# Moving two of the three contraction blocks of the setup product W1·W2ᵀ (with the bias column) from fp32 to split float32r matmuls, with operand parts held in borrowed buffers

A Trainium2 kernel in raw Bass, reviewed for correctness before it was run.

## The reference

~~~python
import numpy as np
import jax
import jax.numpy as jnp
def _softmax(x, axis=-1):
    return jax.nn.softmax(x, axis=axis)
def _gelu(x):
    return jax.nn.gelu(x, approximate=True)
def _silu(x):
    return jax.nn.silu(x)
def _sigmoid(x):
    return jax.nn.sigmoid(x)
def _layernorm(x, axis=-1, eps=1e-05):
    m = jnp.mean(x, axis=axis, keepdims=True)
    v = jnp.var(x, axis=axis, keepdims=True)
    return (x - m) / jnp.sqrt(v + eps)
def _scatter_add(tgt, idx, src, axis=0):
    return tgt.at[idx].add(src)
def _segment_sum(src, seg, n):
    return jax.ops.segment_sum(src, seg, n)
kernel_name = 'mk_adj_resnorm_d1_adj_r2_e5d22d'
def setup_inputs(seed: int=0):
    np.random.seed(seed)
    _w = jnp.asarray
    def _rec_inputs():
        import jax
        import jax.numpy as jnp
        _gk = jax.random.key(seed)
        x = 0.0002141 + 1 * jax.random.normal(jax.random.fold_in(_gk, 1), (128, 64, 384), jnp.float32)
        _a = jax.random.bernoulli(jax.random.fold_in(_gk, 2), 0.125, (128, 64, 64))
        _a = jnp.logical_or(_a, jnp.swapaxes(_a, -1, -2))
        _a = jnp.logical_or(_a, jnp.eye(64, dtype=bool))
        adj = _a.astype(jnp.int32)
        return (x, adj)
    x, adj = _rec_inputs()
    def _L0_gnn_setup():
        import jax, jax.numpy as jnp
        import numpy as np
        B, S, HID, DEP, DS, NTYPES = (8, 128, 384, 64, 384, 45)
        NEG = -1000000000.0
        key = jax.random.key(seed)
        ks = jax.random.split(key, 10)
        sc = lambda fan_in: 1.0 / np.sqrt(fan_in)
        return {'h': jax.random.normal(ks[0], (B, S, HID), dtype=jnp.float32), 'dep_type_matrix': jax.random.randint(ks[1], (B, S, S), 0, NTYPES), 'dep_emb_table': jax.random.normal(ks[2], (NTYPES, DEP), dtype=jnp.float32), 'W1_w': jax.random.normal(ks[3], (HID + DEP, DS), dtype=jnp.float32) * sc(HID + DEP), 'W1_b': jnp.zeros((DS,), dtype=jnp.float32), 'W2_w': jax.random.normal(ks[4], (HID + DEP, DS), dtype=jnp.float32) * sc(HID + DEP), 'W2_b': jnp.zeros((DS,), dtype=jnp.float32), 'gcn_w': jax.random.normal(ks[5], (HID, HID), dtype=jnp.float32) * sc(HID), 'gcn_b': jnp.zeros((HID,), dtype=jnp.float32), 'Wo_w': jax.random.normal(ks[6], (DS, HID), dtype=jnp.float32) * sc(DS), 'Wo_b': jnp.zeros((HID,), dtype=jnp.float32)}
    _L0_gnn_all = _L0_gnn_setup()
    _L0_gnn_in = {k: v for k, v in _L0_gnn_all.items() if k in ('dep_emb_table', 'W1_w', 'W1_b', 'W2_w', 'W2_b', 'gcn_w', 'gcn_b', 'Wo_w', 'Wo_b')}
    del _L0_gnn_all
    return {'x': x, 'adj': adj, 'L0_gnn_dep_emb_table': _L0_gnn_in['dep_emb_table'], 'L0_gnn_W1_w': _L0_gnn_in['W1_w'], 'L0_gnn_W1_b': _L0_gnn_in['W1_b'], 'L0_gnn_W2_w': _L0_gnn_in['W2_w'], 'L0_gnn_W2_b': _L0_gnn_in['W2_b'], 'L0_gnn_gcn_w': _L0_gnn_in['gcn_w'], 'L0_gnn_gcn_b': _L0_gnn_in['gcn_b'], 'L0_gnn_Wo_w': _L0_gnn_in['Wo_w'], 'L0_gnn_Wo_b': _L0_gnn_in['Wo_b']}
def reference(x, adj, L0_gnn_dep_emb_table, L0_gnn_W1_w, L0_gnn_W1_b, L0_gnn_W2_w, L0_gnn_W2_b, L0_gnn_gcn_w, L0_gnn_gcn_b, L0_gnn_Wo_w, L0_gnn_Wo_b):
    import jax
    import jax.numpy as jnp
    def _L0_gnn_ref(h, dep_type_matrix, dep_emb_table, W1_w, W1_b, W2_w, W2_b, gcn_w, gcn_b, Wo_w, Wo_b):
        import jax, jax.numpy as jnp
        import numpy as np
        B, S, HID, DEP, DS, NTYPES = (8, 128, 384, 64, 384, 45)
        NEG = -1000000000.0
        adj = dep_type_matrix != 0
        dep_emb = dep_emb_table[dep_type_matrix]
        hi_t = jnp.einsum('bid,de->bie', h, W1_w[:HID])[:, :, None, :] + jnp.einsum('bijd,de->bije', dep_emb, W1_w[HID:]) + W1_b
        hj_t = jnp.einsum('bjd,de->bje', h, W2_w[:HID])[:, None, :, :] + jnp.einsum('bijd,de->bije', dep_emb, W2_w[HID:]) + W2_b
        relevance = jnp.sum(hi_t * hj_t, axis=-1)
        masked = jnp.where(adj, relevance, NEG)
        A = jax.nn.softmax(masked, axis=2)
        h_syn = h
        for _ in range(1):
            aggregated = jnp.einsum('bij,bjd->bid', A, h_syn)
            h_syn = jax.nn.relu(aggregated @ gcn_w + gcn_b)
        return h_syn @ Wo_w + Wo_b
    x = _layernorm(x + _L0_gnn_ref(x, adj, L0_gnn_dep_emb_table, L0_gnn_W1_w, L0_gnn_W1_b, L0_gnn_W2_w, L0_gnn_W2_b, L0_gnn_gcn_w, L0_gnn_gcn_b, L0_gnn_Wo_w, L0_gnn_Wo_b), axis=-1)
    return x
_drawn_inputs = setup_inputs
def setup_inputs(seed=0):
    import zlib
    import numpy as np
    out = dict(_drawn_inputs(seed))
    spreads = {'L0_gnn_W1_b': (0.0, 0.1),
     'L0_gnn_W2_b': (0.0, 0.1),
     'L0_gnn_gcn_b': (0.0, 0.1),
     'L0_gnn_Wo_b': (0.0, 0.1)}
    factors = {}
    for name, (base, spread) in spreads.items():
        noise = np.random.default_rng([zlib.crc32(name.encode()), seed]).standard_normal(out[name].shape)
        drawn = base * np.exp(spread * noise) if base else spread * noise
        out[name] = jnp.asarray(drawn.astype(out[name].dtype))
    for name, factor in factors.items():
        out[name] = (out[name] * factor).astype(out[name].dtype)
    return out
~~~

## The kernel before

This version passed the check below.

Parts that the change does not touch are left out, as marked.

~~~python
from contextlib import ExitStack
import concourse.bass as bass
from concourse import mybir
F32 = mybir.dt.float32
F32R = mybir.dt.float32r
I32 = mybir.dt.int32
ALU = mybir.AluOpType
ACT = mybir.ActivationFunctionType
AX_X = mybir.AxisListType.X
AX_XY = mybir.AxisListType.XY
P = 128
SQUARE = 32
NEG = 1.0e9
EPS = 1e-5
WARM_UP = 384, 384, 192
SHARE = 256
def gnn_layernorm_kernel(nc, x, x_t, adj, adj_t, edge, biases, w1_t, w2_t, gcn_w, wo_w, wo_b, out):
    HID, TOKENS = x_t.shape
    NODES = adj.shape[2]
    EDIM, NTYPES = edge.shape[0], edge.shape[1] - 2 * HID
    C = HID // P
    PAIRS = 4
    GT = PAIRS * P
    GROUPS = TOKENS // GT
    HALVES = PAIRS // 2
    MIX = PAIRS * NODES
    LAST = GROUPS - 1
# ... lines 28 to 37 left out
    with ExitStack() as ctx:
        def sb(name, shape, dt=F32):
            return ctx.enter_context(nc.sbuf_tensor(name, shape, dt))
        def sem(name):
            return ctx.enter_context(nc.semaphore(name))
        xt_hi = sb("xt_hi", [P, 2, C, GT], F32R)
        xt_lo = sb("xt_lo", [P, 2, C, GT], F32R)
        wo_hi = sb("wo_hi", [P, C, HID], F32R)
        wo_lo = sb("wo_lo", [P, C, HID], F32R)
        z_hi = sb("z_hi", [P, C, GT], F32R)
        z_lo = sb("z_lo", [P, C, GT], F32R)
        sb("gap0", [P, 48])
        m_hi = sb("m_hi", [P, C, HID], F32R)
        m_lo = sb("m_lo", [P, C, HID], F32R)
        hs_hi = sb("hs_hi", [P, C, GT], F32R)
        hs_lo = sb("hs_lo", [P, C, GT], F32R)
        gcn_hi = sb("gcn_hi", [P, C, HID], F32R)
        gcn_lo = sb("gcn_lo", [P, C, HID], F32R)
        ident = sb("ident", [P, P])
        w1t_sb = sb("w1t_sb", [P, C, HID])
        w2t_sb = sb("w2t_sb", [P, C, HID + 1])
        edge_sb = sb("edge_sb", [2 * EDIM, NTYPES + HID])
        emb1_sb, emb2_sb = edge_sb[0:EDIM, 0:NTYPES], edge_sb[EDIM:2 * EDIM, 0:NTYPES]
        w1e_sb, w2e_sb = edge_sb[0:EDIM, NTYPES:], edge_sb[EDIM:2 * EDIM, NTYPES:]
        bias_sb = sb("bias_sb", [P, 3 * C])
        edge_pair = sb("edge_pair", [2 * EDIM, 2])
        b1_sb, b2_sb, gb_sb = (bias_sb[:, n * C:(n + 1) * C] for n in range(3))
        ngb_sb = sb("ngb_sb", [P, C])
        wob_sb = sb("wob_sb", [P, HID])
        gcn_sb = sb("gcn_sb", [P, C, HID])
        wo_sb = sb("wo_sb", [P, C, HID])
        c1_sb = sb("c1_sb", [P, C])
        c2_sb = sb("c2_sb", [P, C])
        c12_sb = sb("c12_sb", [P, C])
        r_sb = sb("r_sb", [P, C])
        k_sb = sb("k_sb", [P, 1])
        xt_sb = sb("xt_sb", [P, 2, C, GT])
        x_sb = sb("x_sb", [P, 2, PAIRS, HID])
        adj_sb = sb("adj_sb", [P, 2, PAIRS, NODES], I32)
# ... lines 77 to 102 left out
        all_max = sb("all_max", [1, 1])
        general = sb("general", [1, 1], I32)
        kinds = sb("kinds", [P, NTYPES], I32)
        ones = sb("ones", [P, 1])
        zero = sb("zero", [P, 1])
        c1_all = sb("c1_all", [P, C, NTYPES])
        c2_all = sb("c2_all", [P, C, NTYPES])
        c12_all = sb("c12_all", [P, C, NTYPES])
        u_all = sb("u_all", [P, C, NTYPES])
        r_all = sb("r_all", [P, C, NTYPES])
        k_all = sb("k_all", [P, NTYPES])
        xu_sb = sb("xu_sb", [P, NTYPES])
        xr_sb = sb("xr_sb", [P, NTYPES])
        onehot = sb("onehot", [P, NODES, NTYPES])
        pick_u = sb("pick_u", [P, NODES])
        pick_r = sb("pick_r", [P, P])
        edges = sb("edges", [P, NODES])
        u_sb = sb("u_sb", [P, C])
        u_diag = onehot[:].rearrange("p m t -> p (m t)")[:, PAIRS * HID:(PAIRS + 1) * HID]
        products = onehot[:].rearrange("p m t -> p (m t)")[:, 0:PAIRS * HID].rearrange("p (q d) -> p q d", d=HID)
        banks = ctx.enter_context(nc.psum_tensor("banks", [P, 8, 512], F32))
        bank = [banks[:, i, :] for i in range(8)]
        score = bank[0]
        SCORE0_BANK = bank[0], bank[7]
        GEMM_BANK = [bank[2], bank[3], bank[1]]
        PROJ_BANK = bank[4:7]
        PROJ1_BANK = bank[1:4]
        M_BANK = bank[4:7]
        U_BANK = bank[7]
        C_BANK = bank[3]
        C_WIDTH = 32
        WARM_BANK = bank[3]
        MIX_BANK = ((4, 4, 6), (5, 5, 7))
        BLOCKS = 0, 2, 1
        K_AT = C * NODES
        edge_loaded = [sem(f"edge_loaded{i}") for i in range(2)]
        emb_ready = sem("emb_ready")
        pair_zero = sem("pair_zero")
        bias_loaded = sem("bias_loaded")
        w12_loaded = [sem(f"w12_loaded{c}") for c in range(C)]
        gcn_loaded = sem("gcn_loaded")
        wob_loaded = sem("wob_loaded")
        wo_loaded = sem("wo_loaded")
        xt0_loaded = sem("xt0_loaded")
        xt_loaded = [sem(f"xt_loaded{i}") for i in range(2)]
        x_loaded = [sem(f"x_loaded{i}") for i in range(2)]
        y_loaded = [sem(f"y_loaded{i}") for i in range(2)]
        y_last_loaded = sem("y_last_loaded")
        adj_loaded = [sem(f"adj_loaded{i}") for i in range(2)]
        stored = [sem(f"stored{i}") for i in range(2)]
        max_zero = sem("max_zero")
        adjmax = sem("adjmax")
        rowmax_ready = sem("rowmax_ready")
        rowmax_mm = sem("rowmax_mm")
        allmax_ready = sem("allmax_ready")
        general_ready = sem("general_ready")
        ident_zero = sem("ident_zero")
        ident_ready = sem("ident_ready")
        warm_zero = sem("warm_zero")
        zero_column = sem("zero_column")
        attn_zero = sem("attn_zero")
        ones_ready = sem("ones_ready")
        c_mm = sem("c_mm")
        ngb_ready = sem("ngb_ready")
        c12_sb_ready = sem("c12_sb_ready")
        c2_ready = sem("c2_ready")
        c1_ready = sem("c1_ready")
        xt0_hi = sem("xt0_hi")
        xt0_lo = sem("xt0_lo")
        m_mm = sem("m_mm")
        m_hi_ready = sem("m_hi_ready")
        m_lo_ready = sem("m_lo_ready")
        rk_mm = sem("rk_mm")
        rk_ready = sem("rk_ready")
        gcn_hi_ready = sem("gcn_hi_ready")
        gcn_lo_ready = sem("gcn_lo_ready")
        u_mm = sem("u_mm")
        u_ready = sem("u_ready")
        u_sb_ready = sem("u_sb_ready")
        u_diag_ready = sem("u_diag_ready")
        wo_hi_ready = sem("wo_hi_ready")
        wo_lo_ready = sem("wo_lo_ready")
        xhi = sem("xhi")
        xlo = sem("xlo")
        negm = sem("negm")
        xb = sem("xb")
# ... lines 189 to 294 left out
        STORES = [HALVES * (GROUPS // 2), HALVES * (GROUPS // 2 - 1) + PAIRS + 1]
        block = ctx.enter_context(nc.Block())
        @block.sync
        def _(sp):
            def load_adj(g, slot):
                for e in range(2):
                    sp.dma_start(adj_sb[e * NODES:(e + 1) * NODES, slot], adj_rows[g][e]).then_inc(adj_loaded[slot], 16)
            sp.dma_start(w2t_sb[:, 0, 0:HID], w2_t[0:P]).then_inc(w12_loaded[0], 16)
            sp.dma_start(w2e_sb, edge[:, NTYPES + HID:]).then_inc(edge_loaded[1], 16)
            for slot in range(2):
                sp.sem_inc(stored[slot], 1)
            for c in range(1, C):
                sp.dma_start(w2t_sb[:, c, 0:HID], w2_t[c * P:(c + 1) * P]).then_inc(w12_loaded[c], 16)
            sp.dma_start(xt_sb[:, 0, :, 0:GT // 2], xt_cols[0][:, :, 0:GT // 2]).then_inc(xt0_loaded, 16)
            sp.dma_start(xt_sb[:, 0, :, GT // 2:GT], xt_cols[0][:, :, GT // 2:GT]).then_inc(xt_loaded[0], 16)
# ... lines 310 to 370 left out
        def _(pe):
            def three(acc, a_hi, a_lo, b_hi, b_lo, first, last):
                pe.matmul(acc, a_hi, b_hi, start=first, stop=False)
                pe.matmul(acc, a_hi, b_lo, start=False, stop=False)
                return pe.matmul(acc, a_lo, b_hi, start=False, stop=last)
            def proj(g, par, into=PROJ_BANK, parts=range(C * C)):
                for part in parts:
# ... lines 378 to 381 left out
                    if c == C - 1:
                        mm.then_inc(proj_mm, 1)
            def score_stage(g, par):
                pe.wait_ge(gt_ready, C * (g + 1))
                for n in range(PAIRS):
                    into = score
                    if static(g, 0):
                        into = SCORE0_BANK[n // HALVES]
                        if n == HALVES:
                            mm.then_inc(score_half, 1)
                            pe.wait_ge(u_ready, 1)
                    for c in range(C):
                        for e in range(2):
                            ts = slice(n * P + e * NODES, n * P + (e + 1) * NODES)
                            mm = pe.matmul(into[e * NODES:(e + 1) * NODES, n * NODES:(n + 1) * NODES],
                                           gt_sb[:, c, ts], xt_sb[:, par, c, ts], start=(c == 0), stop=(c == C - 1))
                mm.then_inc(score_mm, 1)
            def gemm(g):
                for f in range(C):
                    fs = slice(f * P, (f + 1) * P)
                    if static(g, LAST):
                        pe.wait_ge(added, PAIRS * (g - 1))
                    elif not (static(g, 0) or static(g, LAST - 1) and f == C - 1):
                        pe.wait_ge(added, PAIRS * (g - 1) + f + 2)
                    for n, c in enumerate(BLOCKS):
                        if f == 0:
                            pe.wait_ge(zlo, C * g + n + 1)
                        mm = three(gemm_bank(g)[f][:, 0:GT], gcn_hi[:, c, fs], gcn_lo[:, c, fs],
                                   z_hi[:, c, :], z_lo[:, c, :], n == 0, n == C - 1)
                    mm.then_inc(gemm_mm, 1)
            def mix(g, par):
                pe.wait_ge(at_ready, g + 1)
# ... lines 414 to 418 left out
                def pass_of(*streams):
                    for q in range(PAIRS):
                        for f, h in streams:
                            at = MIX * (f % 2)
                            rows = slice(h * NODES, (h + 1) * NODES)
                            for e in range(2):
                                mm = pe.matmul(
                                    bank[MIX_BANK[h][f]][e * NODES:(e + 1) * NODES, at + q * NODES:at + (q + 1) * NODES],
                                    x_sb[rows, par, q, f * P + e * NODES:f * P + (e + 1) * NODES],
                                    at_sb[rows, q * NODES:(q + 1) * NODES], start=True, stop=True)
                    return mm
                pass_of((0, 1), (0, 0))
                pass_of((1, 1), (1, 0)).then_inc(mix_part, 1)
                pass_of((2, 1), (2, 0)).then_inc(mix_mm, 1)
            def out(g, q):
# ... lines 434 to 438 left out
                    pe.wait_ge(hslo, C * (g + 1) + 1)
                elif q == PAIRS - 1 and before(g, LAST - 2):
                    pe.wait_ge(added, PAIRS * g + 1)
                ts = slice(q * P, (q + 1) * P)
                high, low = hs_home(g)
                for n, c in enumerate(BLOCKS):
                    mm = three(out_bank(g, q)[:, 0:HID], high[:, c, ts], low[:, c, ts], wo_hi[:, c, :], wo_lo[:, c, :],
                               n == 0, n == C - 1)
                mm.then_inc(out_mm, 1)
            def warm(n):
                pe.matmul(WARM_BANK[:, 0:n], zero[:].to_broadcast([P, P]), zero[:].to_broadcast([P, n]),
                          start=True, stop=True)
            pe.wait_ge(warm_zero, 1)
            for n in WARM_UP:
                warm(n)
            def m_stage(c):
                pe.wait_ge(w12_loaded[c], 32)
                for d in range(C):
                    mm = pe.matmul(M_BANK[d][:, 0:HID + 1], w1t_sb[:, c, d * P:(d + 1) * P], w2t_sb[:, c, :],
                                   start=(c == 0), stop=(c == C - 1))
                    if c == C - 1:
                        mm.then_inc(m_mm, 1)
            def r_stage(d):
                for c in range(C):
                    for e in range(2):
                        at = d * P + e * NODES
                        pe.matmul(score[e * NODES:(e + 1) * NODES, d * NODES:(d + 1) * NODES],
                                  w2t_sb[:, c, at:at + NODES], c1_sb[:, c:c + 1].to_broadcast([P, NODES]),
                                  start=(c == 0), stop=(c == C - 1))
            pe.wait_ge(zero_column, 1)
            m_stage(0)
            for n in range(2):
                pe.wait_ge(edge_loaded[n], 16)
            pe.wait_ge(emb_ready, 1)
            pair = edge_pair[:].rearrange("p (n o) -> p n o", o=1).to_broadcast([2 * EDIM, 2, C_WIDTH])
            for c in range(C):
                mm = pe.matmul(C_BANK[:, 2 * c * C_WIDTH:2 * (c + 1) * C_WIDTH], edge_sb[:, NTYPES + c * P:NTYPES + (c + 1) * P],
                               pair, start=True, stop=True)
            mm.then_inc(c_mm, 1)
            pe.wait_ge(c2_ready, 2)
            for d in range(C):
                for e in range(2):
                    at = d * P + e * NODES
                    pe.matmul(M_BANK[d][e * NODES:(e + 1) * NODES, HID:HID + 1], w1t_sb[:, 0, at:at + NODES],
                              c2_sb[:, 0:1], start=False, stop=False)
            m_stage(1)
            m_stage(2)
            pe.wait_ge(c1_ready, 1)
            for d in range(C):
                r_stage(d)
            pe.wait_ge(c12_sb_ready, 1)
            pe.wait_ge(ones_ready, 1)
            pe.matmul(score[:, K_AT:K_AT + C], ones[:].to_broadcast([P, P]), c12_sb[:],
                      start=True, stop=True).then_inc(rk_mm, 1)
            pe.wait_ge(m_lo_ready, C)
            pe.wait_ge(u_sb_ready, 1)
            pe.wait_ge(xt0_lo, C)
            pe.wait_ge(xlo, 1)
            proj(0, 0, PROJ_BANK, range(C))
            pe.wait_ge(u_diag_ready, 1)
            pe.matmul(U_BANK[:, 0:HID], ones[:].to_broadcast([P, P]), u_diag, start=True, stop=True).then_inc(u_mm, 1)
            proj(0, 0, PROJ_BANK, range(C, C * C))
            pe.wait_ge(xlo, 2)
            proj(1, 1, PROJ1_BANK, range(2))
            def body(g, par):
# ... lines 504 to 506 left out
                if static(g, 0):
                    proj(1, 1, PROJ1_BANK, range(2, C * C))
                    return
                if static(g, 1):
                    pe.wait_ge(gcn_lo_ready, 1)
                gemm(g - 1)
                if static(g, LAST):
# ... lines 514 to 520 left out
                    for q in range(PAIRS):
                        out(g, q)
                    return
                pe.wait_ge(xlo, g + 2)
                proj(g + 1, 1 - par)
# ... lines 526 to 533 left out
            with pe.If(is_general(pe)):
                for slot in range(2):
                    pe.wait_ge(stored[slot], 1 + 16 * STORES[slot])
                for n, w, emb in ((0, w1e_sb, emb1_sb), (1, w2e_sb, emb2_sb)):
                    for c in range(C):
                        mm = pe.matmul(bank[1 + n][:, c * NTYPES:(c + 1) * NTYPES], w[:, c * P:(c + 1) * P], emb,
                                       start=True, stop=True)
                mm.then_inc(c_all_mm, 1)
                pe.wait_ge(c_all_ready, 1)
                pe.wait_ge(c12_ready, 1)
                for n, (w, c_all) in enumerate(((w1t_sb, c2_all), (w2t_sb, c1_all))):
                    for f in range(C):
                        for c in range(C):
                            pe.matmul(bank[3 + n][:, f * NTYPES:(f + 1) * NTYPES], w[:, c, f * P:(f + 1) * P],
                                      c_all[:, c, :], start=(c == 0), stop=(c == C - 1))
                for c in range(C):
                    mm = pe.matmul(bank[5][:, 0:NTYPES], ones[:].to_broadcast([P, P]), c12_all[:, c, :],
                                   start=(c == 0), stop=(c == C - 1))
                mm.then_inc(tables_mm, 1)
                pe.wait_ge(tables_ready, 1)
                with pe.Fori(0, TOKENS // P) as n:
# ... lines 555 to 561 left out
                    for acc, table in ((bank[2][:, 0:HID], gcn_sb), (bank[3][:, 0:NTYPES], u_all),
                                       (bank[4][:, 0:NTYPES], r_all)):
                        for c in range(C):
                            mm = pe.matmul(acc, xt_sb[:, 0, c, 0:P], table[:, c, :],
                                           start=(c == 0), stop=(c == C - 1))
                    mm.then_inc(pair_x_mm, 1)
                    pe.wait_ge(pair_x_ready, n + 1)
                    for c in range(C):
                        pe.matmul(score[:, 0:P], gt_sb[:, c, 0:P], xt_sb[:, 0, c, 0:P], start=(c == 0), stop=False)
                    pe.wait_ge(pair_pick, 6 * n + 3)
                    pe.matmul(score[:, 0:P], pick_r[:], ident[:], start=False, stop=True).then_inc(pair_score_mm, 1)
                    pe.wait_ge(pair_attn, n + 1)
                    pe.transpose(score[:, P:2 * P], attn[:, 0, :], ident[:]).then_inc(pair_turn_mm, 1)
                    pe.wait_ge(pair_at_ready, n + 1)
                    for f in range(C):
                        mm = pe.matmul(bank[5][:, f * P:(f + 1) * P], x_sb[:, 1, 0, f * P:(f + 1) * P],
                                       at_sb[:, 0:P], start=True, stop=True)
                    mm.then_inc(pair_mix_mm, 1)
                    pe.wait_ge(pair_hs_ready, n + 1)
                    for c in range(C):
                        mm = pe.matmul(bank[6][:, 0:HID], hs_sb[:, c, 0:P], wo_sb[:, c, :],
                                       start=(c == 0), stop=(c == C - 1))
                    mm.then_inc(pair_out_mm, 1)
        @block.scalar
        def _(act):
            act.dma_start(w1t_sb[:, 0], w1_t[0:P]).then_inc(w12_loaded[0], 16)
            act.dma_start(edge_sb[0:EDIM], edge[:, 0:NTYPES + HID]).then_inc(edge_loaded[0], 16)
            act.dma_start(bias_sb[:], biases).then_inc(bias_loaded, 16)
            for c in range(1, C):
                act.dma_start(w1t_sb[:, c], w1_t[c * P:(c + 1) * P]).then_inc(w12_loaded[c], 16)
            def split_x(g, slot):
                act.wait_ge(xt_loaded[slot], 16 * (half(g, slot) + 1))
                act.copy(xt_hi[:, slot], xt_sb[:, slot]).then_inc(xhi, 1)
            def project_out(g, of=PROJ_BANK, parts=range(C)):
                for f in parts:
                    act.wait_ge(proj_mm, C * g + f + 1)
                    act.activation(gt_sb[:, f, :], of[f][:, 0:GT], ACT.Identity,
                                   bias=r_sb[:, f:f + 1]).then_inc(gt_ready, 1)
            def row_terms(g):
                act.wait_ge(xu_ready, g + 1)
                act.activation(srow[:], xu_row[:], ACT.Identity, bias=k_sb[:, 0:1]).then_inc(srow_ready, 1)
            def normalise_last(g, slot, n, pairs):
                act.wait_ge(nmr_ready, n)
                for q in pairs:
                    at = column(g, q)
                    a = act.activation(y_home(g, slot)[:, q, :], y_home(g, slot)[:, q, :], ACT.Identity,
                                       bias=nmr[:, at:at + 1], scale=rstd[:, at:at + 1])
                a.then_inc(y_end, 1)
            act.wait_ge(xt0_loaded, 16)
            for c in range(C):
                act.copy(xt_hi[:, 0, c, 0:GT // 2], xt_sb[:, 0, c, 0:GT // 2]).then_inc(xt0_hi, 1)
            act.wait_ge(xt_loaded[0], 16)
            act.copy(xt_hi[:, 0, :, GT // 2:GT], xt_sb[:, 0, :, GT // 2:GT]).then_inc(xhi, 1)
            for d in range(C):
                act.wait_ge(m_mm, d + 1)
                act.copy(m_hi[:, d, :], M_BANK[d][:, 0:HID]).then_inc(m_hi_ready, 1)
            split_x(1, 1)
            act.wait_ge(gcn_loaded, 16)
            act.copy(gcn_hi[:], gcn_sb[:]).then_inc(gcn_hi_ready, 1)
            act.wait_ge(rk_ready, 2)
            project_out(0)
            row_terms(0)
            act.wait_ge(wo_loaded, 16)
            act.copy(wo_hi[:], wo_sb[:]).then_inc(wo_hi_ready, 1)
            def weigh(g):
                if static(g, 0):
                    act.wait_ge(masked_half, 3)
# ... lines 629 to 636 left out
            def split_z(g):
                act.wait_ge(mix_part, g + 1)
                for n, f in enumerate(BLOCKS):
                    if n == 1:
                        act.wait_ge(mix_mm, g + 1)
                    elif n == C - 1:
                        act.wait_ge(zlo, C * g + 1)
                    act.copy(by_graph(z_hi[:, f, :]), mixed(f)).then_inc(zhi, 1)
            def hidden(g):
                if static(g, 0):
# ... lines 647 to 656 left out
            def body(g, par):
                if static(g, 0):
                    weigh(g)
                    project_out(1, PROJ1_BANK)
                    return
                split_z(g - 1)
                if static(g, 1):
# ... lines 664 to 680 left out
            for q in range(PAIRS - 1):
                normalise_last(LAST, 1, q + 4, (q,))
            end, at = y_home(LAST, 1)[:, PAIRS - 1, SHARE:HID], column(LAST, PAIRS - 1)
            act.wait_ge(nmean_ready, 1)
            act.activation(end, end, ACT.Identity, bias=nmean[:, 0:1]).then_inc(centred, 1)
            act.wait_ge(rstd_ready, LAST + 5)
            act.wait_ge(centred, 1)
            act.activation(end, end, ACT.Identity, bias=zero[:, 0:1], scale=rstd[:, at:at + 1]).then_inc(tail_ready, 1)
            act.wait_ge(tail_ready, 1)
            act.dma_start(out_rows[LAST][:, PAIRS - 1, SHARE:HID], end).then_inc(stored[1], 16)
            with act.If(is_general(act)):
                with act.Fori(0, TOKENS // P) as n:
# ... lines 693 to 695 left out
                    act.wait_ge(pair_turn_mm, n + 1)
                    act.copy(at_sb[:, 0:P], score[:, P:2 * P]).then_inc(pair_at_ready, 1)
                    act.wait_ge(pair_mix_mm, n + 1)
                    for f in range(C):
# ... lines 700 to 703 left out
        def _(dve):
# ... lines 705 to 718 left out
            def statistics(g, slot, q):
                dve.wait_ge(added, PAIRS * g + q + 1)
                dve.bn_stats(stats[:, q, :], y_home(g, slot)[:, q, :]).then_inc(statd, 1)
            def residual(g, slot, q):
                add_x(g, slot, q)
                statistics(g, slot, q)
            def moments(g, pairs):
                for q in pairs:
                    a = dve.bn_aggr(mv[:, column(g, q), :], stats[:, q, :])
                a.then_inc(aggrd, 1)
            def normalise(g, slot, n, pairs):
                dve.wait_ge(rstd_ready, n)
                for q in pairs:
                    at = column(g, q)
                    a = dve.tensor_scalar(y_home(g, slot)[:, q, :], y_home(g, slot)[:, q, :], mv[:, at, 0:1], rstd[:, at:at + 1],
                                          ALU.subtract, ALU.mult)
                a.then_inc(y_ready, 1)
            dve.memset(zero[:], 0.0).then_inc(warm_zero, 1)
            dve.memset(w2t_sb[:, 0, HID:HID + 1], 0.0).then_inc(zero_column, 1)
            dve.memset(attn[:], 0.0).then_inc(attn_zero, 1)
            dve.memset(ones[:], 1.0).then_inc(ones_ready, 1)
            dve.memset(adj_max[:], 0).then_inc(max_zero, 1)
            dve.memset(edge_pair[:], 0.0).then_inc(pair_zero, 1)
            dve.wait_ge(pair_zero, 1)
            dve.wait_ge(edge_loaded[0], 16)
            dve.tensor_copy(edge_pair[0:EDIM, 0:1], emb1_sb[:, 1:2])
            dve.tensor_copy(edge_pair[EDIM:2 * EDIM, 1:2], emb1_sb[:, 1:2]).then_inc(emb_ready, 1)
            dve.tensor_copy(emb2_sb, emb1_sb)
            dve.wait_ge(bias_loaded, 16)
            dve.tensor_scalar(ngb_sb[:], gb_sb, -1.0, None, ALU.mult).then_inc(ngb_ready, 1)
            dve.wait_ge(c_mm, 1)
            dve.tensor_tensor(w2t_sb[:, 1:C, HID], C_BANK[:, 3 * C_WIDTH:2 * C * C_WIDTH:2 * C_WIDTH], b2_sb[:, 1:C],
                              ALU.add).then_inc(c2_ready, 1)
            dve.tensor_tensor(c2_sb[:], C_BANK[:, C_WIDTH:2 * C * C_WIDTH:2 * C_WIDTH], b2_sb, ALU.add).then_inc(c2_ready, 1)
            dve.tensor_tensor(c1_sb[:], C_BANK[:, 0:2 * C * C_WIDTH:2 * C_WIDTH], b1_sb, ALU.add).then_inc(c1_ready, 1)
            dve.wait_ge(c2_ready, 2)
            dve.wait_ge(c1_ready, 1)
            dve.tensor_tensor(c12_sb[:], c1_sb[:], c2_sb[:], ALU.mult).then_inc(c12_sb_ready, 1)
            for c in range(C):
                dve.wait_ge(xt0_hi, c + 1)
                dve.tensor_tensor(xt_lo[:, 0, c, 0:GT // 2], xt_sb[:, 0, c, 0:GT // 2],
                                  f32(xt_hi[:, 0, c, 0:GT // 2]), ALU.subtract).then_inc(xt0_lo, 1)
            for d in range(C):
                dve.wait_ge(m_hi_ready, d + 1)
                dve.tensor_tensor(m_lo[:, d, :], M_BANK[d][:, 0:HID], f32(m_hi[:, d, :]),
                                  ALU.subtract).then_inc(m_lo_ready, 1)
            dve.tensor_copy(u_sb[:], banks[:, 4:7, HID]).then_inc(u_sb_ready, 1)
            dve.wait_ge(ident_ready, 1)
            dve.wait_ge(u_sb_ready, 1)
            for d in range(C):
                a = dve.tensor_scalar(u_diag[:, d * P:(d + 1) * P], ident[:], u_sb[:, d:d + 1], None, ALU.mult)
            a.then_inc(u_diag_ready, 1)
            dve.wait_ge(rk_mm, 1)
            dve.tensor_copy(r_sb[:], score[:, 0:K_AT:NODES]).then_inc(rk_ready, 1)
            dve.tensor_reduce(k_sb[:], score[:, K_AT:K_AT + C], AX_X, ALU.add).then_inc(rk_ready, 1)
# ... lines 774 to 777 left out
            dve.wait_ge(gcn_hi_ready, 1)
            dve.tensor_tensor(gcn_lo[:], gcn_sb[:], f32(gcn_hi[:]), ALU.subtract).then_inc(gcn_lo_ready, 1)
            def most(slot):
                dve.tensor_tensor(adj_max[:], adj_max[:], adj_sb[:, slot], ALU.max).then_inc(adjmax, 1)
            def low_z(g):
                for n, f in enumerate(BLOCKS):
                    dve.wait_ge(zhi, C * g + n + 1)
                    for h in range(HALVES):
                        a = dve.tensor_tensor(by_graph(z_lo[:, f, :])[:, h], mixed(f)[:, h],
                                              by_graph(f32(z_hi[:, f, :]))[:, h], ALU.subtract)
                    a.then_inc(zlo, 1)
            def low_hidden(g, f):
                dve.wait_ge(less_ready, C * g + f + 1)
                dve.scalar_tensor_tensor(hs_home(g)[1][:, f, :], gemm_bank(g)[f][:, 0:GT], ngb_sb[:, f:f + 1],
                                         less_sb[:, f, :], ALU.max, ALU.subtract).then_inc(hslo, 1)
            def turn(g):
                dve.wait_ge(normed, 2 * (g + 1))
# ... lines 795 to 804 left out
            def mask_scores(pairs, into, slot, done, count):
                qs = slice(pairs.start, pairs.stop)
                for q in pairs:
                    a = dve.scalar_tensor_tensor(rel[:, q, :], into[:, q * NODES:(q + 1) * NODES],
# ... lines 809 to 879 left out
            dve.wait_ge(aggrd, LAST + 5)
            dve.tensor_scalar(veps[:, at:at + 1], mv[:, at, 1:2], EPS, None, ALU.add).then_inc(veps_end, 1)
            dve.tensor_scalar(nmean[:], mv[:, at, 0:1], -1.0, None, ALU.mult).then_inc(nmean_ready, 1)
            dve.wait_ge(rowmax_mm, 1)
            dve.tensor_reduce(all_max[:], score[0:1, 0:P], AX_X, ALU.max).then_inc(allmax_ready, 1)
# ... lines 885 to 887 left out
            dve.tensor_scalar(end[:, 0:SHARE], end[:, 0:SHARE], mv[:, at, 0:1], rstd[:, at:at + 1],
                              ALU.subtract, ALU.mult).then_inc(y_ready, 1)
            with dve.If(is_general(dve)):
                dve.memset(ones[:], 1.0)
# ... lines 892 to 910 left out
                with dve.Fori(0, TOKENS // P) as n:
# ... lines 912 to 953 left out
                    for h in range(2):
                        ps = slice(h * NODES, (h + 1) * NODES)
                        a = dve.tensor_tensor(attn[ps, 0, ps], prob[ps, 0, :],
                                              rsum[ps, 0:1].to_broadcast([NODES, NODES]), ALU.mult)
# ... lines 958 to 970 left out
                    dve.tensor_scalar(y_sb[:, 0, 0, :], y_sb[:, 0, 0, :], mv[:, 0, 0:1], rstd[:, 0:1],
                                      ALU.subtract, ALU.mult).then_inc(pair_y_ready, 1)
        @block.gpsimd
        def _(pool):
            def split_x(g, slot):
                pool.wait_ge(xhi, g + 1)
                pool.tensor_tensor(xt_lo[:, slot], xt_sb[:, slot], f32(xt_hi[:, slot]),
                                   ALU.subtract).then_inc(xlo, 1)
            def mask(g, slot):
                pool.tensor_scalar(neg_sb[:, slot], adj_sb[:, slot], NEG, -NEG, ALU.mult, ALU.add).then_inc(negm, 1)
# ... lines 981 to 988 left out
            def inverse_std(n, g, qs):
                qs = slice(column(g, qs.start), column(g, qs.start) + qs.stop - qs.start)
                pool.wait_ge(aggrd, n)
                pool.tensor_tensor(veps[:, qs], mv[:, qs, 1], eps_sb[:, qs], ALU.add).then_inc(veps_ready, 1)
                pool.wait_ge(veps_ready, n)
                pool.tensor_tensor(rstd[:, qs], veps[:, qs], mhalf[:, qs], ALU.pow).then_inc(rstd_ready, 1)
            def shift(n, g, pairs):
                pool.wait_ge(rstd_ready, n)
                for q in pairs:
                    at = column(g, q)
                    a = pool.tensor_scalar(nmr[:, at:at + 1], mv[:, at, 0:1], rstd[:, at:at + 1], -1.0, ALU.mult, ALU.mult)
                a.then_inc(nmr_ready, 1)
            pool.memset(mhalf[:], -0.5)
            pool.memset(eps_sb[:], EPS)
            pool.iota(kinds[:], pattern=[[1, NTYPES]], base=0, channel_multiplier=0).then_inc(kinds_ready, 1)
            pool.memset(ident[:], 0.0).then_inc(ident_zero, 1)
            pool.wait_ge(ident_zero, 1)
            pool.affine_select(out=ident[:], in_=ident[:], compare_op=ALU.not_equal, fill=1.0, base=0,
                               pattern=[[-1, P]], channel_multiplier=1).then_inc(ident_ready, 1)
            pool.wait_ge(xhi, 1)
            pool.tensor_tensor(xt_lo[:, 0, :, GT // 2:GT], xt_sb[:, 0, :, GT // 2:GT],
                               f32(xt_hi[:, 0, :, GT // 2:GT]), ALU.subtract).then_inc(xlo, 1)
            split_x(1, 1)
            pool.wait_ge(adj_loaded[0], 32)
            mask(0, 0)
            pool.wait_ge(wob_loaded, 16)
            def body(g, par):
                if not (static(g, 0) or static(g, 1) or static(g, LAST)):
                    inverse_std(g - 1, g - 2, slice(0, PAIRS))
                pool.wait_ge(normed, 2 * (g + 1))
                if before(g, LAST):
                    pool.wait_ge(adj_loaded[1 - par], 32 * (half(g + 1, 1 - par) + 1))
                if static(g, 1):
                    pool.wait_ge(wo_hi_ready, 1)
                    pool.tensor_tensor(wo_lo[:], wo_sb[:], f32(wo_hi[:]), ALU.subtract).then_inc(wo_lo_ready, 1)
                    pool.wait_ge(xu_ready, g + 2)
                elif not (static(g, 0) or static(g, LAST)):
                    pool.wait_ge(y_ready, HALVES * (g - 1))
                if not static(g, 0):
                    bias_x(g - 1, 1 - par)
                if static(g, LAST):
                    bias_x(g, par)
                    inverse_std(g - 1, g - 2, slice(0, PAIRS))
                    shift(g - 1, g - 2, range(PAIRS))
                    for h in range(HALVES):
                        inverse_std(g + h, g - 1, slice(2 * h, 2 * h + 2))
                        shift(g + h, g - 1, (2 * h, 2 * h + 1))
                    return
                mask(g + 1, 1 - par)
                if before(g, LAST - 1):
                    split_x(g + 2, par)
            run(pool, body)
            for q in range(PAIRS - 1):
                inverse_std(LAST + 2 + q, LAST, slice(q, q + 1))
                shift(LAST + 2 + q, LAST, (q,))
            end = slice(column(LAST, PAIRS - 1), column(LAST, PAIRS - 1) + 1)
            pool.wait_ge(veps_end, 1)
            pool.tensor_tensor(rstd[:, end], veps[:, end], mhalf[:, end], ALU.pow).then_inc(rstd_ready, 1)
# ... lines 1047 to 1052 left out
def kernel(x, adj, L0_gnn_dep_emb_table, L0_gnn_W1_w, L0_gnn_W1_b, L0_gnn_W2_w, L0_gnn_W2_b,
# ... lines 1054 to 1060 left out
    def columns(b):
        return np.asarray(b).reshape(-1, P).T
    laid_out = {
        "x": x,
# ... lines 1065 to 1077 left out
    for name, a in laid_out.items():
        a = np.ascontiguousarray(a)
        arrays[f"in_{name}_dram"] = a
        args.append(nc.dram_tensor(f"in_{name}_dram", a.shape, mybir.dt.from_np(a.dtype), kind="ExternalInput").ap())
    out = nc.dram_tensor("out_0_dram", x.shape, F32, kind="ExternalOutput").ap()
# ... lines 1083 to 1086 left out
~~~

## The change

The setup phase forms M = W1·W2ᵀ and the vector u, held in column HID, with fp32 matmuls. This version keeps block 0 in fp32 and splits blocks 1 and 2 of both weights into float32r high and low parts, so that `three` accumulates hi·hi, hi·lo and lo·hi into the same banks. ScalarE rounds the high parts, GpSimd makes W1's low parts, and VectorE makes W2's low parts and splits the c2 column. The parts are held in `z_hi`, `hs_hi` and `hs_lo`, which are idle until the main loop, and the row widens to `HID + 2` so that the moving operand has an even width.

~~~diff
--- before.py
+++ after.py
@@ -54,9 +54,9 @@
         gcn_hi = sb("gcn_hi", [P, C, HID], F32R)
         gcn_lo = sb("gcn_lo", [P, C, HID], F32R)
         ident = sb("ident", [P, P])
         w1t_sb = sb("w1t_sb", [P, C, HID])
-        w2t_sb = sb("w2t_sb", [P, C, HID + 1])
+        w2t_sb = sb("w2t_sb", [P, C, HID + 2])
         edge_sb = sb("edge_sb", [2 * EDIM, NTYPES + HID])
         emb1_sb, emb2_sb = edge_sb[0:EDIM, 0:NTYPES], edge_sb[EDIM:2 * EDIM, 0:NTYPES]
         w1e_sb, w2e_sb = edge_sb[0:EDIM, NTYPES:], edge_sb[EDIM:2 * EDIM, NTYPES:]
         bias_sb = sb("bias_sb", [P, 3 * C])
@@ -117,8 +117,16 @@
         pick_u = sb("pick_u", [P, NODES])
         pick_r = sb("pick_r", [P, P])
         edges = sb("edges", [P, NODES])
         u_sb = sb("u_sb", [P, C])
+        w1_parts = z_hi[:].rearrange("p c t -> p (c t)")
+        w2_parts = hs_hi[:].rearrange("p c t -> p (c t)"), hs_lo[:].rearrange("p c t -> p (c t)")
+        W2 = HID + 2
+        def w1_part(c, low):
+            at = (2 * (c - 1) + low) * HID
+            return w1_parts[:, at:at + HID]
+        def w2_part(c, low):
+            return w2_parts[c - 1][:, low * W2:(low + 1) * W2]
         u_diag = onehot[:].rearrange("p m t -> p (m t)")[:, PAIRS * HID:(PAIRS + 1) * HID]
         products = onehot[:].rearrange("p m t -> p (m t)")[:, 0:PAIRS * HID].rearrange("p (q d) -> p q d", d=HID)
         banks = ctx.enter_context(nc.psum_tensor("banks", [P, 8, 512], F32))
         bank = [banks[:, i, :] for i in range(8)]
@@ -159,15 +167,22 @@
         ident_zero = sem("ident_zero")
         ident_ready = sem("ident_ready")
         warm_zero = sem("warm_zero")
         zero_column = sem("zero_column")
+        zero_parts = sem("zero_parts")
         attn_zero = sem("attn_zero")
         ones_ready = sem("ones_ready")
         c_mm = sem("c_mm")
         ngb_ready = sem("ngb_ready")
         c12_sb_ready = sem("c12_sb_ready")
         c2_ready = sem("c2_ready")
         c1_ready = sem("c1_ready")
+        w1_hi = sem("w1_hi")
+        w2_hi = sem("w2_hi")
+        w1_lo = sem("w1_lo")
+        w2_lo = sem("w2_lo")
+        c2_hi = sem("c2_hi")
+        c2_lo = sem("c2_lo")
         xt0_hi = sem("xt0_hi")
         xt0_lo = sem("xt0_lo")
         m_mm = sem("m_mm")
         m_hi_ready = sem("m_hi_ready")
@@ -453,10 +468,17 @@
                 warm(n)
             def m_stage(c):
                 pe.wait_ge(w12_loaded[c], 32)
                 for d in range(C):
-                    mm = pe.matmul(M_BANK[d][:, 0:HID + 1], w1t_sb[:, c, d * P:(d + 1) * P], w2t_sb[:, c, :],
-                                   start=(c == 0), stop=(c == C - 1))
+                    pe.matmul(M_BANK[d][:, 0:W2], w1t_sb[:, c, d * P:(d + 1) * P], w2t_sb[:, c, :],
+                              start=(c == 0), stop=False)
+            def m_parts(c):
+                pe.wait_ge(w1_lo, c)
+                pe.wait_ge(w2_lo, c)
+                for d in range(C):
+                    ds = slice(d * P, (d + 1) * P)
+                    mm = three(M_BANK[d][:, 0:W2], w1_part(c, 0)[:, ds], w1_part(c, 1)[:, ds],
+                               w2_part(c, 0), w2_part(c, 1), False, c == C - 1)
                     if c == C - 1:
                         mm.then_inc(m_mm, 1)
             def r_stage(d):
                 for c in range(C):
@@ -480,10 +502,11 @@
                 for e in range(2):
                     at = d * P + e * NODES
                     pe.matmul(M_BANK[d][e * NODES:(e + 1) * NODES, HID:HID + 1], w1t_sb[:, 0, at:at + NODES],
                               c2_sb[:, 0:1], start=False, stop=False)
-            m_stage(1)
-            m_stage(2)
+            pe.wait_ge(c2_lo, 1)
+            m_parts(1)
+            m_parts(2)
             pe.wait_ge(c1_ready, 1)
             for d in range(C):
                 r_stage(d)
             pe.wait_ge(c12_sb_ready, 1)
@@ -606,8 +629,12 @@
                     at = column(g, q)
                     a = act.activation(y_home(g, slot)[:, q, :], y_home(g, slot)[:, q, :], ACT.Identity,
                                        bias=nmr[:, at:at + 1], scale=rstd[:, at:at + 1])
                 a.then_inc(y_end, 1)
+            for c in range(1, C):
+                act.wait_ge(w12_loaded[c], 32)
+                act.copy(w1_part(c, 0), w1t_sb[:, c, :]).then_inc(w1_hi, 1)
+                act.copy(w2_part(c, 0)[:, 0:HID], w2t_sb[:, c, 0:HID]).then_inc(w2_hi, 1)
             act.wait_ge(xt0_loaded, 16)
             for c in range(C):
                 act.copy(xt_hi[:, 0, c, 0:GT // 2], xt_sb[:, 0, c, 0:GT // 2]).then_inc(xt0_hi, 1)
             act.wait_ge(xt_loaded[0], 16)
@@ -733,9 +760,9 @@
                     a = dve.tensor_scalar(y_home(g, slot)[:, q, :], y_home(g, slot)[:, q, :], mv[:, at, 0:1], rstd[:, at:at + 1],
                                           ALU.subtract, ALU.mult)
                 a.then_inc(y_ready, 1)
             dve.memset(zero[:], 0.0).then_inc(warm_zero, 1)
-            dve.memset(w2t_sb[:, 0, HID:HID + 1], 0.0).then_inc(zero_column, 1)
+            dve.memset(w2t_sb[:, :, HID:HID + 2], 0.0).then_inc(zero_column, 1)
             dve.memset(attn[:], 0.0).then_inc(attn_zero, 1)
             dve.memset(ones[:], 1.0).then_inc(ones_ready, 1)
             dve.memset(adj_max[:], 0).then_inc(max_zero, 1)
             dve.memset(edge_pair[:], 0.0).then_inc(pair_zero, 1)
@@ -745,14 +772,34 @@
             dve.tensor_copy(edge_pair[EDIM:2 * EDIM, 1:2], emb1_sb[:, 1:2]).then_inc(emb_ready, 1)
             dve.tensor_copy(emb2_sb, emb1_sb)
             dve.wait_ge(bias_loaded, 16)
             dve.tensor_scalar(ngb_sb[:], gb_sb, -1.0, None, ALU.mult).then_inc(ngb_ready, 1)
+            def low_weights(c):
+                dve.wait_ge(w2_hi, c)
+                dve.tensor_tensor(w2_part(c, 1)[:, 0:HID], w2t_sb[:, c, 0:HID], f32(w2_part(c, 0)[:, 0:HID]),
+                                  ALU.subtract).then_inc(w2_lo, 1)
+            dve.wait_ge(zero_column, 1)
+            for c in range(1, C):
+                for low in range(2):
+                    a = dve.tensor_copy(w2_part(c, low)[:, HID:W2], w2t_sb[:, 0, HID:W2])
+            a.then_inc(zero_parts, 1)
+            low_weights(1)
             dve.wait_ge(c_mm, 1)
             dve.tensor_tensor(w2t_sb[:, 1:C, HID], C_BANK[:, 3 * C_WIDTH:2 * C * C_WIDTH:2 * C_WIDTH], b2_sb[:, 1:C],
                               ALU.add).then_inc(c2_ready, 1)
             dve.tensor_tensor(c2_sb[:], C_BANK[:, C_WIDTH:2 * C * C_WIDTH:2 * C_WIDTH], b2_sb, ALU.add).then_inc(c2_ready, 1)
             dve.tensor_tensor(c1_sb[:], C_BANK[:, 0:2 * C * C_WIDTH:2 * C_WIDTH], b1_sb, ALU.add).then_inc(c1_ready, 1)
             dve.wait_ge(c2_ready, 2)
+            dve.wait_ge(zero_parts, 1)
+            for c in range(1, C):
+                a = dve.tensor_copy(w2_part(c, 0)[:, HID:HID + 1], w2t_sb[:, c, HID:HID + 1])
+            a.then_inc(c2_hi, 1)
+            dve.wait_ge(c2_hi, 1)
+            for c in range(1, C):
+                a = dve.tensor_tensor(w2_part(c, 1)[:, HID:HID + 1], w2t_sb[:, c, HID:HID + 1],
+                                      f32(w2_part(c, 0)[:, HID:HID + 1]), ALU.subtract)
+            a.then_inc(c2_lo, 1)
+            low_weights(2)
             dve.wait_ge(c1_ready, 1)
             dve.tensor_tensor(c12_sb[:], c1_sb[:], c2_sb[:], ALU.mult).then_inc(c12_sb_ready, 1)
             for c in range(C):
                 dve.wait_ge(xt0_hi, c + 1)
@@ -1004,8 +1051,11 @@
             pool.memset(ident[:], 0.0).then_inc(ident_zero, 1)
             pool.wait_ge(ident_zero, 1)
             pool.affine_select(out=ident[:], in_=ident[:], compare_op=ALU.not_equal, fill=1.0, base=0,
                                pattern=[[-1, P]], channel_multiplier=1).then_inc(ident_ready, 1)
+            for c in range(1, C):
+                pool.wait_ge(w1_hi, c)
+                pool.tensor_tensor(w1_part(c, 1), w1t_sb[:, c, :], f32(w1_part(c, 0)), ALU.subtract).then_inc(w1_lo, 1)
             pool.wait_ge(xhi, 1)
             pool.tensor_tensor(xt_lo[:, 0, :, GT // 2:GT], xt_sb[:, 0, :, GT // 2:GT],
                                f32(xt_hi[:, 0, :, GT // 2:GT]), ALU.subtract).then_inc(xlo, 1)
             split_x(1, 1)
~~~

## The check

The check is the build for the chip, then a run in the instruction-level simulator with its race detector on. The run must end, and the outputs must be finite and agree with the reference within bounds. The ways it can end:

A. it passes
B. a data race: two accesses to the same memory (SBUF, PSUM or DRAM) that nothing orders, a PSUM bank conflict among them
C. a semaphore race: a wait that different increments can meet, or an increment or clear that is not ordered with a wait and can change what the wait sees
D. deadlock or hang: instructions wait on each other for ever, whether the build finds the cycle, the simulator stops, or the run times out
E. NaN or inf turns up in an output or on the way
F. wrong values: finite, but they differ from the reference by more than the check allows
G. a read of memory that was never written or still holds another tile's data, or an access out of bounds
H. the build refuses the kernel: no space, an operand or instruction that the hardware rules do not allow, or a check of the builder such as low-precision accumulation
I. the chip stops the program with an error

## The review, before the run

**Extents.** `z_hi` has 3·512 = 1536 elements per partition. `w1_part` starts at 0, 384, 768 and 1152 and ends at 1536, which is an exact fit. Each `w2_part` pair takes 2·386 = 772 of 1536. The output `M_BANK[d][:, 0:W2]` is 386 fp32 columns, inside one 512-column bank. `w2t_sb` grows by 12 bytes per partition.

**Uninitialised reads.** Column 385 is the new risk.
- For block 0 it is covered by `dve.memset(w2t_sb[:, :, HID:HID+2], 0.0)`, and PE waits `zero_column` before `m_stage(0)`.
- For blocks 1 and 2, four `tensor_copy` instructions write columns 384:386 of every part. The c2 split then overwrites column 384 only.
- Columns 0:384 come from ScalarE (high) and `low_weights` (low).
- `w1_part` is fully written by ScalarE (high) and GpSimd (low).

**Order of the parts.**
- W1: ScalarE waits `w12_loaded[c]` ≥ 32 (two loads of 16) and increments `w1_hi`. GpSimd waits `w1_hi` ≥ c and increments `w1_lo`. PE waits `w1_lo` ≥ c.
- W2 takes the same route through `w2_hi`, VectorE and `w2_lo`.
- PE no longer waits on `w12_loaded[1]` and `w12_loaded[2]` itself, yet `r_stage` reads those blocks of `w2t_sb`. The chain through ScalarE and `w2_lo` ≥ 2 covers that. The old `split_x` on GpSimd already relies on such a chain.
- c2 column: `zero_column` is waited before the copies and before the later overwrite of `w2t_sb[:, 1:C, HID]`. `zero_parts` orders the zero copies before the c2 high and low writes, and `c2_hi` orders high before low. PE waits `c2_lo` before `m_parts(1)`, after both blocks' column parts are written.

**Concurrent writes side by side.** ScalarE fills columns 0:384 of a part while VectorE writes 384:386, and these bytes are disjoint. The strided write of `w2t_sb[:, 1:C, HID]` runs beside reads of columns 0:384. The passing version had the same strided write unordered against the DMA of block 2, so strides are evidently judged exactly.

**Borrowed buffers used again.** `split_z(0)` writes `z_hi` after `mix_part`, which PE raises long after `m_parts`. ScalarE has also waited on `m_mm`, behind GpSimd's `w1_lo`. `hs_hi` and `hs_lo` are next written after gemm(0), and VectorE has passed `m_hi_ready` by then. The elided lines could hold another early user of these buffers, but no visible line does.

**Semaphore counts.** `w1_hi`, `w2_hi`, `w1_lo` and `w2_lo` each reach 2 from one in-order engine. `zero_parts`, `c2_hi` and `c2_lo` reach 1. `m_mm` still gets C increments, now in `m_parts(2)`, one per bank after its last matmul. Roughly 120 semaphores plus 7 stays below the 256 on the core stated in the Trainium skill's overview page, of which some are reserved.

**Deadlock.** ScalarE's new loop waits only on DMAs already issued. VectorE raises `emb_ready` before it waits for `w2_hi` and then `c_mm`, and PE needs only `warm_zero`, `zero_column`, `emb_ready` and loads to raise `c_mm`. GpSimd waits on ScalarE alone. There is no cycle.

**PSUM accumulation.** Block 0 starts each bank over all 386 columns, the c2 correction adds to column 384, and every later matmul has start=False. The stop falls on the final lo·hi. By the PSUM page of the Trainium skill, bits set by the first write make the rest add. Each bank is read only after its own `m_mm`.

**Numerics and build.** Dropping lo·lo is the approximation the other products already use. Every writer of the borrowed tensors writes float32r, and `f32(...)` views are only read. Widths 386 and 128 are even.

**Least trusted place.** This is the mixed fp32 and float32r accumulation group at width 386 over borrowed storage. Nothing shown forbids it.

Chances: A 0.87, B 0.04, C 0.01, D 0.01, E 0.01, F 0.02, G 0.01, H 0.03, I 0.00.

Forecast: A

## The result

The version passed the check. It also gave the right result on a Trainium2 chip.

## Which parts matter

Each of these was run through the same check:

- the change without its part at lines 755 to 1008 (from `dve.wait_ge(c1_ready, 1)`) of the kernel before: deadlocked ("DeadlockException: Deadlock detected! / simulate(): machine quiescent with 16 timeline(s) still parked — deadlock: /   core 0 I-1605: parked on SemWait { wait: SyncWait { sync_type: semaphore, id: 149, ant_name: Some("m_mm"), wait_mode: sem_ge_imm, wait_value: Some(1), wait_reg: None }, receive_overhead_ns: 8 }")

## Why

The change holds because each column range of the new parts is written by one engine, with a counted wait in front of its reader. Every part is also filled to the width that the matmul reads.

**W1 and W2 parts.** ScalarE waits `act.wait_ge(w12_loaded[c], 32)`, rounds block `c` of both weights and raises `w1_hi` and `w2_hi`. GpSimd waits `pool.wait_ge(w1_hi, c)` and VectorE waits `dve.wait_ge(w2_hi, c)`. Each subtracts and raises `w1_lo` or `w2_lo`. PE then waits on both in `m_parts(c)`, so it starts behind the high and the low parts alike.

The old PE waits on `w12_loaded[1]` and `w12_loaded[2]` are gone, but `r_stage` still reads those blocks of `w2t_sb`. The `w2_lo` wait at 2 covers this, because VectorE's subtraction stands behind ScalarE's copy and that copy stands behind the loads.

**The bias column.** VectorE first zeroes columns `HID:W2` of four parts. It waits `zero_parts`, copies the high column, waits `c2_hi`, subtracts and raises `c2_lo`. PE waits `c2_lo` before `m_parts(1)`. If that wait were dropped, PE could read the column as zero or half split (not run). If the zero copies covered only column `HID`, column 385 of the moving operand would never have been written (not run).

**The run with a part left out.** Lines 755 to 1008 place the omitted part as the c2 split with `low_weights(2)` on VectorE, and GpSimd's two subtractions. In code order PE meets `pe.wait_ge(c2_lo, 1)` first. `m_parts(1)` and `m_parts(2)` follow, and the second holds the only visible raise of `m_mm`.

ScalarE meets `act.wait_ge(m_mm, d + 1)` later in its own stream. The message shows a wait on `m_mm` for 1, which fits that line at d = 0. So ScalarE waits for PE, and PE waits for a `c2_lo` that no instruction raises. `w1_lo` would have stayed at 0 and `w2_lo` at 1 as well. The message says 16 timelines were parked and only one is printed, so PE's position is read from the code.

**Accumulation.** `m_stage(0)` opens each bank with `start=(c == 0)` over all 386 columns. The correction matmul and `three` use `False`, so they add. `m_mm` moved to each bank's last matmul in `m_parts(2)`. Had it stayed in `m_stage`, which is now called only for block 0, it would never have been raised (not run).

**Borrowed storage.** The parts end at element 1536 of 1536 in `z_hi` and at 772 of 1536 in `hs_hi` and `hs_lo`. `split_z` writes `z_hi` again on ScalarE, which has by then waited for all three `m_mm` increments.

**Not settled.** The full version passed with the race detector on and gave the right result on the chip. No run tests a single wait alone, and none shows how much numerical margin is left. What other use the lines left out make of these buffers is covered only by those two results.

## On a chip

A simulator pass leaves open how silicon accumulates fp32 and float32r matmuls in one bank. The page "PSUM — Partial Sum Buffer" of the Trainium skill says that a `first_mm` of one group that clears another group's bits gives wrong numbers and no error, so only a comparison catches it. The comparison on a Trainium2 chip came out right; whether it holds under other engine timings, nothing shown settles.

## The review in hindsight

The forecast was right. Two of its steps deserve note. One followed `w12_loaded` through ScalarE and VectorE to `w2_lo` after PE's own wait had gone. The other noted that `m_mm` "still gets C increments, now in `m_parts(2)`". The run with a part left out bears out that `m_mm` now stands behind the new producers, though not its count: without the raise of `c2_lo`, W1's low parts and W2's low part of block 2, a wait on `m_mm` for 1 parks for ever.

The place named as least trusted, the mixed fp32 and float32r accumulation at width 386, held in the simulator and on the chip. The review closed it with "Nothing shown forbids it". Its PSUM paragraph covers the flags, since block 0 writes all 386 columns first and every later matmul adds, but it does not cover the mixing of the two dtypes.

One further gap is small. The review settled the reuse of `hs_hi` and `hs_lo` by saying they are written after gemm(0), when VectorE has passed `m_hi_ready`, but it quoted no line for the first of these.

## What to carry to other kernels

When a matmul's operands move from loaded tensors to derived parts, follow every other reader of the loaded tensors too, and find the chain that replaces each wait that was dropped. Check that the completion increment moved with the last matmul and that each semaphore in front of it has a producer; the run here without some of those producers deadlocked, and the one wait printed is on the completion semaphore behind them. When a row is widened, trace who writes each new column of every part before the matmul reads it.
